# Decoder layer with self-attention, gated cross-attention and mixture-of-experts feed-forward

A Trainium2 kernel in raw Bass, and a series of changes to it. Each change is traced through the code, then its result is given.

The kernel pushes 4096 tokens, as 32 tiles in 8 groups of 4, through self-attention, a gated cross-attention, and a feed-forward with one shared expert and eight routed experts. All five engines run their own streams, and named semaphores with counted waits order them. For routing, DVE computes a slot for every token and choice, Pool scatters 64 tiles of rows into `slots`, and SP loads `slots` back in 71 tiles through eight `xr` buffers. PE turns each tile and multiplies it by the weights of the expert named in `texpi`, ACT applies the Gelu, DVE scales by the gate, and Pool scatters the result into `routed`. Tiles 0 to 23 come from `early_table`, built on the first half's counts, and the rest from `late_table`.

## The inputs

The reference program's inputs, by name, type and shape:

~~~text
x: float32 [64, 64, 128]
ctx_1024: float32 [64, 64, 128]
L0_attn_mask: bool [4, 256]
L0_attn_W_qk: float32 [128, 1024]
L0_attn_W_v: float32 [128, 128]
L0_attn_W_out: float32 [128, 128]
L0_attn_b_out: float32 [128]
L0_attn_conv: float32 [8, 21]
L0_xattn_w_igate: float32 [4, 384]
L0_xattn_b_igate: float32 [4]
L0_xattn_w_fgate: float32 [4, 384]
L0_xattn_b_fgate: float32 [4]
L0_xattn_ln_weight: float32 [128]
L0_ffn_shared_up: float32 [1, 128, 512]
L0_ffn_shared_down: float32 [1, 512, 128]
L0_ffn_routed_up: float32 [8, 128, 512]
L0_ffn_routed_down: float32 [8, 512, 128]
L0_ffn_router_w: float32 [128, 8]
~~~

## The kernel

This version passes the check below. Parts that the changes do not touch are left out, as marked.

~~~python
import concourse.bass as bass
from concourse import mybir
from contextlib import ExitStack
F32 = mybir.dt.float32
F32R = mybir.dt.float32r
BF16 = mybir.dt.bfloat16
I32 = mybir.dt.int32
ALU = mybir.AluOpType
ACT = mybir.ActivationFunctionType
AX = mybir.AxisListType
P = 128
B, S, D = 64, 64, 128
NT = B * S // P
GT = 4
NG = NT // GT
W = GT * P
H, DQ = 8, 64
DV = D // H
MAXPOS = 10
NH, DH = 4, 32
FF, E = 512, 8
FC = FF // P
FILL_TILES = 2 * NT + E
SLOT_TILES = FILL_TILES - 1
EARLY = 24
IN_LOOP = 56
LATE = SLOT_TILES - EARLY
ROW = D + 2
GATE, DEST = D, D + 1
DUMP = 9
REG = B * S + P
NR = NG // 2
RT = 2 * GT
BIG = 1e30
LN_EPS = 1e-5
N_CONST, N_TABLES = 20, 27
class Steps:
    def __init__(self, eng, sem):
        self.eng, self.sem, self.base, self.n = eng, sem, 0, 0
    def __call__(self, ins):
        self.n += 1
        ins.then_inc(self.sem, 1)
        self.eng.wait_ge(self.sem, self.base + self.n)
    def start(self, base):
        self.base, self.n = base, 0
def pause(eng, sem, value, passed):
    eng.wait_ge(sem, value)
    eng.sem_inc(passed, 1)
def spread(ap, shape):
    return ap.unsqueeze(len(shape) - 1).broadcast_to(shape)
def decoder_layer(nc, x, ctx_in, w_qk, w_v, w_out, b_out, conv, w_ig, b_ig, w_fg, b_fg, ln_w,
                  sh_up, sh_down, ro_up, ro_down, router_w, out):
    es = ExitStack()
    def sb(name, shape, dt=F32):
        return es.enter_context(nc.sbuf_tensor(name, shape, dt))
    def sem(name):
        return es.enter_context(nc.semaphore(name))
    pair = es.enter_context(nc.psum_tensor("pair", [P, 2, 512], F32))
    bank = [pair[:, n, :] for n in range(2)]
    bank += [es.enter_context(nc.psum_tensor(f"bank{n}", [P, 512], F32)) for n in range(2, 8)]
# ... lines 61 to 63 left out
    conv_pad = nc.dram_tensor("conv_pad", (H, P), F32, kind="Internal").ap()
    slots = nc.dram_tensor("slots", (E * REG + FILL_TILES * P, ROW), F32, kind="Internal").ap()
    routed = nc.dram_tensor("routed", (2 * B * S + DUMP * P, D), F32, kind="Internal").ap()
    tkr = sb("tkr", [P, NT, ROW])
    tok = tkr[:, :, 0:D]
    x2T = sb("x2T", [P, NT * P])
    wup = sb("wup", [P, E * FF])
    wdn = sb("wdn", [P, E * FC * D])
    sup = sb("sup", [P, FF])
    sdn = sb("sdn", [P, FC, D])
    ident = sb("ident", [P, P])
    identb = sb("identb", [P, P], BF16)
# ... lines 76 to 91 left out
    HR = P // GT
# ... lines 93 to 98 left out
    xT = sb("xT", [P, W])
    zbuf = sb("zbuf", [P, max(H * W, NT * ROW)])
    z = [a[:, 0:H * W].rearrange("p (h w) -> p h w", h=H) for a in (zbuf, wup)]
    tk1 = zbuf[:, 0:NT * ROW].rearrange("p (t r) -> p t r", r=ROW)
    prob = sb("prob", [P, GT, H * S])
    wqk = prob[:, 0:2, :].rearrange("p a b -> p (a b)")
# ... lines 105 to 195 left out
    NX = 8
# ... lines 197 to 219 left out
    def g4(t):
        return bass.ds(t, GT)
    SH_BANK = [0, 1, 7, 3]
    FIN_BANK = [4, 5, 0, 1, 2, 3, 6, 7]
    A_TILES = [(3, g + 1) for g in range(NG - 3)] + [(4, NG - 2), (0, NG - 2), (4, NG - 1)]
    D_TILES = [(1, g + 1) for g in range(NG - 3)] + [(0, NG - 3), (4, NG - 2), (0, NG - 2)]
    def total(t):
        g, k = t // GT, t % GT
        return bank[FIN_BANK[g]][:, k * D:(k + 1) * D]
    def x_bank(g):
        return bank[4 if g == 0 else 0]
    def c_bank(g):
        return bank[5 if g == 0 else 1]
    block = es.enter_context(nc.Block())
    @block.sync
    def _(sp):
        def load_x(g):
            r = slice(g * GT, g * GT + GT)
            if g > 1:
                sp.wait_ge(s["ld_tok"], 16 * (g - 1))
            sp.dma_start(tok[:, r, :], x_tok[:, r, :]).then_inc(s["ld_tok1" if g == 1 else "ld_tok"], 16)
        sp.dma_start(cin[:, :], conv).then_inc(s["ld_conv"], 16)
        load_x(0)
# ... lines 243 to 265 left out
        def context(g):
            if g > 0:
                sp.wait_ge(s["cT_ps"], g)
            sp.dma_start(cs[:, :, :], ctx_tok[:, g * GT:g * GT + GT, :]).then_inc(s["cs_ok"], 16)
# ... lines 270 to 283 left out
        def load_slots(t, n):
            row = sp.value_load(toffi[0:1, bass.ds(t, 1)], min_val=0, max_val=E * REG + (SLOT_TILES - 1) * P)
            sp.dma_start(xr[n][:, :], slots[bass.ds(row, P), :]).then_inc(ld_xr[n], 16)
        def slot_loop(lo, hi):
            with sp.Fori(lo, hi) as i:
                for n in range(NX):
                    sp.wait_ge(sc_y[n % 4], 16 * (2 * i - 1 + n // 4))
                    load_slots(i * NX + n, n)
        sp.wait_ge(s["toff_ok"], 1)
        for b in range(NR // 2):
            sp.wait_ge(scat[b], 16 * 2 * RT)
        for n in range(NX):
            load_slots(n, n)
        sp.wait_ge(s["cnt_ok"], 1)
        for e in range(E):
            row = sp.value_load(padi[0:1, e:e + 1], min_val=0, max_val=E * REG - P)
            sp.dma_start(slots[bass.ds(row, P), :], slots[E * REG + e * P:E * REG + e * P + P, :]).then_inc(s["st_pad"], 16)
        slot_loop(1, EARLY // NX)
        sp.wait_ge(s["toff_ok"], 2)
        sp.wait_ge(s["st_pad"], 16 * E)
        for b in range(NR // 2, NR):
            sp.wait_ge(scat[b], 16 * 2 * RT)
        slot_loop(EARLY // NX, SLOT_TILES // NX)
        for n in range(SLOT_TILES % NX):
            sp.wait_ge(sc_y[n % 4], 16 * (2 * (SLOT_TILES // NX) - 1 + n // 4))
            load_slots(SLOT_TILES - SLOT_TILES % NX + n, n)
        for n in range(4):
            sp.wait_ge(sc_y[n], 16 * len(range(n, SLOT_TILES, 4)))
        for g in range(NG):
            r = slice(g * GT, g * GT + GT)
            if g >= 2:
                sp.wait_ge(ld_y[max(g - 3, 0)], 32)
            for k, y in enumerate((y0, y1)):
                sp.dma_start(y[:, r, :], routed[k * B * S:(k + 1) * B * S, :].rearrange("(p t) d -> p t d", t=NT)[:, r, :])\
                    .then_inc(ld_y[g], 16)
        for g in range(NG):
# ... lines 320 to 325 left out
    def _(pool):
        st = Steps(pool, s["const_p"])
        def x_lo(g, q):
            pool.wait_ge(s["xhi_ok"], g + 1)
            pool.wait_ge(s["z_ps"], H * g)
            pool.wait_ge(s["xT_ok"], g + 1)
            pool.tensor_tensor(xT_lo[:, :], xTp[q][:, :], xT_hi[:, :], ALU.subtract).then_inc(s["xlo_ok"], 1)
        def bias_in(g):
            r = g4(g * GT) if not isinstance(g, int) else slice(g * GT, g * GT + GT)
            pool.wait_ge(s["ld_attn"], 16 * 3)
            pool.wait_ge(s["xT_ps"], g + 1)
# ... lines 337 to 359 left out
        st(pool.iota(io_e[:, :], [[-1, E]], base=E, channel_multiplier=0, allow_small_or_imprecise_dtypes=True))
        st(pool.iota(io_128[:, :], [[P, NT]], base=0, channel_multiplier=0, allow_small_or_imprecise_dtypes=True))
        st(pool.iota(io_reg[:, :], [[REG, E]], base=0, channel_multiplier=0, allow_small_or_imprecise_dtypes=True))
        st(pool.iota(io_full[:, :], [[P, NT]], base=P - 1, channel_multiplier=0, allow_small_or_imprecise_dtypes=True))
        st(pool.iota(io_tau[:, :], [[1, LATE]], base=0, channel_multiplier=0, allow_small_or_imprecise_dtypes=True))
        st(pool.iota(ext[:, :, 0], [[REG, E]], base=0, channel_multiplier=0, allow_small_or_imprecise_dtypes=True))
        st(pool.iota(tkr[:, :, :].bitcast(I32)[:, :, DEST], [[1, NT]], base=0, channel_multiplier=NT))
        bias_in(0)
        x_lo(1, 1)
        bias_in(1)
        st(pool.memset(prefill[:, :, :], 0.0))
        pool.iota(prefill[:, :, :].bitcast(I32)[:, :, DEST], [[P, DUMP]], base=2 * B * S,
                  channel_multiplier=1).then_inc(s["pre_ok"], 1)
        for q in range(2):
            pool.memset(qblk[q][:, :, :, :], 0.0).then_inc(s["qzero_ok"], 1)
        with pool.Fori(1, NG // 2) as i:
            for n in range(2):
                bias_in(2 * i + n)
                x_lo(2 * i + n, n)
        def weighted(g):
            pool.wait_ge(s["h_ok"], 2 * g + 2)
            if g > 0:
                pool.wait_ge(s["res1_ok"], g)
            pool.tensor_tensor(hlw[:, :, :].rearrange("p (k h) d -> p k (h d)", k=GT),
                               hst[g % 2][:, :, :].rearrange("p (k h) d -> p k (h d)", k=GT),
                               lnw[:, :].unsqueeze(1).broadcast_to([P, GT, D]), ALU.mult).then_inc(s["hlw_ok"], 1)
        def scatter(n):
            t, k = n // 2, n % 2
            g = t // GT
            if n % (2 * GT) == 0:
                pool.wait_ge(s["slot_ok"], g // 2 + 1)
                pool.wait_ge(s["tk_ok"], 16 * (g + 1))
            pool.indirect_dma_start(slots, bass.IndirectOffsetOnAxis(ap=slot[:, k, t:t + 1], axis=0),
                                    (tkr, tk1)[k][:, t, :], None).then_inc(scat[g // 2], 16)
        def in_group(g):
            first = 2 * GT * (g - 5)
            pool.wait_ge(s["dd_ps"], GT * g + 1)
            scatter(first)
            pool.wait_ge(s["dd_ps"], GT * g + 2)
            scatter(first + 1)
            pool.wait_ge(s["dd_ps"], GT * g + 3)
            scatter(first + 2)
            pool.wait_ge(s["u_ps"], GT * g + 1)
            scatter(first + 3)
            pool.wait_ge(s["dd_ps"], GT * g + 4)
            scatter(first + 4)
            pool.wait_ge(s["u_ps"], GT * g + 2)
            scatter(first + 5)
            pool.wait_ge(s["lg_ps"], g - 1)
            scatter(first + 6)
            pool.wait_ge(s["u_ps"], GT * g + 4)
            scatter(first + 7)
        def in_shared(g):
            first = 2 * GT * 3 + 2 + 4 * (g - 1)
            pool.wait_ge(s["shu_ps"], FC * g + 2)
            scatter(first)
            pool.wait_ge(s["shu_ps"], FC * g + FC)
            scatter(first + 1)
            pool.wait_ge(s["shk_ps"], 3 * (g - 1) + 2)
            scatter(first + 2)
            pool.wait_ge(s["shd_ps"], g)
            scatter(first + 3)
        pool.wait_ge(s["s_ps"], NT)
        pool.iota(tk1[:, :, :].bitcast(I32)[:, :, DEST], [[1, NT]], base=B * S, channel_multiplier=NT).then_inc(s["iota_ok"], 1)
        pool.wait_ge(s["iota_ok"], 1)
        for g in range(1, NG + 1):
            weighted(g - 1)
            if 5 <= g < NG:
                in_group(g)
        pool.wait_ge(s["x2T_ps"], NG - 1)
        scatter(2 * GT * 3)
        pool.wait_ge(s["lg_ps"], NG - 1)
        scatter(2 * GT * 3 + 1)
        for g in range(1, NG):
            in_shared(g)
        pool.wait_ge(s["shk_ps"], 3 * (NG - 1) + 2)
        scatter(IN_LOOP - 2)
        pool.wait_ge(s["shd_ps"], NG)
        scatter(IN_LOOP - 1)
        def rows_out(t, n):
            pause(pool, s["y_ok"], t + 1, s["passed_pool"])
            pool.indirect_dma_start(routed, bass.IndirectOffsetOnAxis(ap=xr[n][:, :].bitcast(I32)[:, DEST:DEST + 1], axis=0),
                                    yr[n % 4][:, :], None).then_inc(sc_y[n % 4], 16)
        for t in range(2 * NX):
            rows_out(t, t % NX)
            if t % 2 == 0 and IN_LOOP + t // 2 < 2 * NT:
                scatter(IN_LOOP + t // 2)
        with pool.Fori(2, SLOT_TILES // NX) as i:
            for n in range(NX):
                rows_out(NX * i + n, n)
        for n in range(SLOT_TILES % NX):
            rows_out(SLOT_TILES - SLOT_TILES % NX + n, n)
    @block.scalar
    def _(act):
        def x_hi(g, q):
            act.wait_ge(s["xT_ok"], g + 1)
            act.wait_ge(s["z_ps"], H * g)
            act.activation(xT_hi[:, :], xTp[q][:, :], ACT.Copy).then_inc(s["xhi_ok"], 1)
        def x_evac(g, q):
            act.wait_ge(s["xT_ps"], g + 1)
            act.activation(xTp[q][:, :], bank[7][:, :], ACT.Copy).then_inc(s["xT_ok"], 1)
        def z_evac(g, h, q):
            act.wait_ge(s["z_ps"], H * g + h + 1)
            act.activation(z[q][:, h, :], bank[4 + h % 2][:, :], ACT.Copy).then_inc(s["z_ok"], 1)
        def exps(g, k):
            act.wait_ge(s["logit_ok"], GT * g + k + 1)
            act.activation(prob[:, k, :], prob[:, k, :], ACT.Exp).then_inc(s["exp_ok"], 1)
        def pT_evac(g, k):
            act.wait_ge(s["pT_ps"], GT * g + k + 1)
            act.activation(probT[:, :], bank[6][:, :], ACT.Copy).then_inc(s["pT_ok"], 1)
        def oT_evac(g, k):
            act.wait_ge(s["oT_ps"], GT * g + k + 1)
            act.activation(oT[:, :], bank[2 + k % 2][:, 136:136 + P], ACT.Copy).then_inc(s["oT_ok"], 1)
        def rsqrt(mv_sem, need, src, ln_out, ln_sem, r_out, r_sem, count):
            act.wait_ge(mv_sem, need)
            act.activation(ln_out, src, ACT.Ln, bias=eps[:, 0:1]).then_inc(ln_sem, 1)
            act.wait_ge(ln_sem, count)
            act.activation(r_out, ln_out, ACT.Exp, scale=-0.5).then_inc(r_sem, 1)
# ... lines 478 to 485 left out
        def turned_x(g):
            act.wait_ge(s["x1T_ps"], g + 1)
            act.activation(xTp[g % 2][:, :], x_bank(g)[:, :], ACT.Copy).then_inc(s["x1T_ok"], 1)
        def turned_ctx(g):
            act.wait_ge(s["cT_ps"], g + 1)
            act.activation(cT[g % 2][:, :], c_bank(g)[:, :], ACT.Copy).then_inc(s["cT_ok"], 1)
        def queries(g, h):
            r = slice(h * DH, (h + 1) * DH)
            act.activation(qblk[g % 2][r, :, h, :], x_bank(g)[r, :].rearrange("p (n s) -> p n s", s=S),
                           ACT.Copy).then_inc(s["qblk_ok"], 1)
        def values(g):
            act.wait_ge(s["vc_ps"], g + 1)
            act.activation(vals[g % 2][:, :, :, 0:DH], c_bank(g)[:, :].rearrange("p (k h d) -> p k h d", k=GT, h=NH),
                           ACT.Copy).then_inc(s["vals_ok"], 1)
# ... lines 500 to 558 left out
        def rsqrt_a(g):
            rsqrt(s["mv_ok"], GT * g + GT, mv[:, :, 1], lnv[:, :], s["lnv_ok"], rstd[:, :], s["rstd_ok"], g + 1)
# ... lines 561 to 567 left out
        for w in range(2):
            for e in range(2):
                act.activation(wq_cut[0][:, w, :, e, :], wqk_cut[:, w, :, e, :], ACT.Copy,
                               scale=DQ ** -0.5 if w == 0 else 1.0).then_inc(s["wq_ok"], 1)
        act.wait_ge(s["xlo_ok"], 1)
        x_evac(0, 0)
# ... lines 574 to 592 left out
        def x2_keep(g):
            act.wait_ge(s["x2T_ps"], g + 1)
            act.activation(x2T[:, g * W:(g + 1) * W], bank[2][:, :], ACT.Copy).then_inc(s["x2e_ok"], 1)
        def probabilities(r):
            act.wait_ge(s["lmax_ok"], r + 1)
            act.activation(lg[:, :, :], lg[:, :, :], ACT.Exp).then_inc(s["lexp_ok"], 1)
        def floors(g):
            act.wait_ge(s["fl_ps"], g + 1)
            act.activation(floor[g % 2][:, :, :], bank[7][:, 2 * P:3 * P].rearrange("p (k r) -> p k r", k=GT)[:, :, 0:NH],
                           ACT.Copy).then_inc(s["floor_ok"], 1)
        def decays(g, k):
            act.wait_ge(s["dd_ps"], GT * g + k + 1)
            act.activation(decay[:, k % 2, :], bank[3 + k % 2][:, 256:512], ACT.Exp).then_inc(s["decay_ok"], 1)
        def heads_of(j):
            return bank[5 + j][:, 0:264].rearrange("p (n d) -> p n d", d=DH + 1)[:, :, 0:DH]
# ... lines 608 to 613 left out
        def squares(g):
            for j in range(2):
                act.activation(hsq[:, 8 * j:8 * j + 8, :], heads_of(j), ACT.Square).then_inc(s["hsq_ok"], 1)
            act.activation(nsq[:, :], nrm[:, :, :].rearrange("p k h -> p (k h)"), ACT.Square, scale=LN_EPS ** 0.5,
                           bias=neps[:, 0:1]).then_inc(s["nsq_ok"], 1)
# ... lines 619 to 623 left out
        def rsqrt_x(g):
            rsqrt(s["mv1_ok"], GT * g + GT, mv[:, :, 1], lnv[:, :], s["lnv1_ok"], rstd[:, :], s["rstd1_ok"], g + 1)
# ... lines 626 to 666 left out
        def x2_high(g):
            if g >= 2:
                act.wait_ge(s["shu_ps"], FC * (g - 1))
            act.wait_ge(s["x2e_ok"], g + 1)
            act.activation(x2_hi[g % 2], x2T[:, g * W:(g + 1) * W], ACT.Copy).then_inc(s["xhi_ok"], 1)
# ... lines 672 to 685 left out
        def shared_gelu(g):
            for c in range(FC):
                act.wait_ge(s["shu_ps"], FC * g + c + 1)
                act.activation(shT[g % 2][:, c, :], bank[SH_BANK[c]][:, :], ACT.Gelu).then_inc(s["sh_ok"], 1)
        x2_keep(NG - 2)
# ... lines 691 to 703 left out
        def gelu(t, n):
            act.wait_ge(s["up_ps"], t + 1)
            act.activation(hT[:, n % 2, :], bank[2 + n % 2][:, :], ACT.Gelu).then_inc(s["hT_ok"], 1)
# ... lines 707 to 730 left out
    def _(pe):
        mm = pe.matmul
        def warm(n):
            for _ in range(n):
                mm(bank[4][:, 0:P], ident[:, :], ident[:, :], start=True, stop=True)
# ... lines 736 to 755 left out
        def proj(g, k):
            pe.wait_ge(s["oT_ok"], GT * g + k + 1)
            mm(bank[2 + k % 2][:, 264:264 + D], oT[:, :], wo[:, :], start=True, stop=True).then_inc(s["pr_ps"], 1)
        def out_turn(g, k):
            pe.wait_ge(s["o_ok"], GT * g + k + 1)
            pe.transpose(bank[2 + k % 2][:, 136:136 + P], o[:, :], ident[:, :]).then_inc(s["oT_ps"], 1)
# ... lines 762 to 867 left out
        def centred(g):
            for k in range(GT):
                m = mm(c_bank(g)[:, k * P:(k + 1) * P], cT[g % 2][:, k * P:(k + 1) * P], cen[:, :], start=True, stop=True)
            m.then_inc(s["vc_ps"], 1)
        def gates(g):
            pe.wait_ge(s["x1T_ok"], g + 1)
# ... lines 874 to 908 left out
        out_turn(NG - 1, 2)
        pe.wait_ge(s["read_ok"], NT)
        turn_ctx(1)
        heads(NG - 1, 3)
# ... lines 913 to 916 left out
        def floors(g):
            pause(pe, s["emx_ok"], g + 1, s["passed_pe"])
            pe.transpose(bank[7][:, 2 * P:3 * P], emx[:, :], ident[:, :]).then_inc(s["fl_ps"], 1)
# ... lines 920 to 937 left out
        def av(g, k):
            q = g % 2
            if k == 0:
                pe.wait_ge(s["vals_ok"], g + 1)
            if g > 0 and k % 2 == 0:
                pe.wait_ge(s["hsq_ok"], 2 * g - 1 + k // 2)
            pause(pe, s["c_ok"], GT * g + k + 1, s["passed_pe"])
            for h in range(NH):
                for a in range(2):
                    r = slice(a * S, (a + 1) * S)
                    c = (k % 2) * 132 + h * 33
                    m = mm(bank[5 + k // 2][r, c:c + 33], cmat[r, k % 2, h * S:(h + 1) * S],
                           vals[q][r, k, h, :], start=True, stop=True)
            m.then_inc(s["u_ps"], 1)
        def x2_turn(g):
            pe.wait_ge(s["x2_ok"], GT * g + GT)
            if g > 0:
                pe.wait_ge(s["lg_ok"], g)
            if g >= 2:
                pe.wait_ge(s["rk_ok"], min(g // 2, NR - 2) if g < NG - 2 else (g + 1) // 2 - 1)
            for k in range(GT):
                m = pe.transpose(bank[2][:, k * P:(k + 1) * P], tok[:, g * GT + k, :], ident[:, :])
            m.then_inc(s["x2T_ps"], 1)
        def router(g):
            pe.wait_ge(s["x2e_ok"], g + 1)
            for k in range(GT):
                m = mm(bank[2][:, k * E:(k + 1) * E], x2T[:, g * W + k * P:g * W + (k + 1) * P], rw[:, :], start=True, stop=True)
            m.then_inc(s["lg_ps"], 1)
        def ranks(r):
            pe.wait_ge(s["hotb_ok"], r + 1)
            pe.wait_ge(s["lg_ok"], 2 * r + 2 if r != NR - 2 else NG - 1)
            hb = hotb[:, :, :].rearrange("p t e -> p (t e)")
            mm(bank[2][:, 0:RT * E], trib[:, :], hb, start=True, stop=True)
            mm(bank[2][:, RT * E:2 * RT * E], onesb[:, :], hb, start=True, stop=True).then_inc(s["rank_ps"], 1)
        def sh_up_mm(g, chunks=range(FC)):
            for c in chunks:
                if g >= 1:
                    pe.wait_ge(s["sh_ok"], FC * (g - 1) + c + 1)
                if c == 0:
                    pe.wait_ge(s["xlo_ok"], NG + 2 + g)
                u, f = bank[SH_BANK[c]][:, :], slice(c * P, (c + 1) * P)
                mm(u, sup_hi[:, f], x2_hi[g % 2], start=True, stop=False)
                mm(u, sup_lo[:, f], x2_hi[g % 2], start=False, stop=False)
                mm(u, sup_hi[:, f], x2_lo[g % 2], start=False, stop=True).then_inc(s["shu_ps"], 1)
        def group_b(g):
            now, last = 0 <= g < NG, 0 <= g - 2 < NG
# ... lines 984 to 988 left out
            if after:
                gates(g + 1)
            if g >= 4 and g % 2 == 0:
                ranks((g - 4) // 2)
            if after:
                centred(g + 1)
# ... lines 995 to 1000 left out
            if last:
                x2_turn(g - 2)
            if now:
                qk(g, 3)
# ... lines 1005 to 1017 left out
            if g == NG - 1:
                pe.wait_ge(s["c_ok"], NT - 1)
                sh_up_mm(0, [3])
            if last:
                router(g - 2)
            if second:
                turn_x(g + 2)
            if now:
                av(g, 3)
        pe.wait_ge(s["res_ok"], NT + GT)
        for g in range(NG):
            group_b(g)
        def sh_down_mm(g):
            pe.wait_ge(s["sh_ok"], FC * g + FC)
            if g >= 2:
                pe.wait_ge(s["base_ok"], g - 1)
            for k in range(GT):
                for c in range(FC):
                    m = mm(bank[4 + g % 2][:, k * D:(k + 1) * D], shT[g % 2][:, c, k * P:(k + 1) * P], sdn[:, c, :],
                           start=(c == 0), stop=(c == FC - 1))
                m.then_inc(s["shk_ps"] if k < GT - 1 else s["shd_ps"], 1)
        def hot_pe(n):
            for _ in range(n):
                mm(bank[4][:, 0:P], ident[:, :], ident[:, :], start=True, stop=True)
        pe.wait_ge(s["c_ok"], NT)
        hot_pe(8)
        x2_turn(NG - 2)
        hot_pe(12)
        router(NG - 2)
        sh_up_mm(1)
        ranks(NR - 2)
        pe.wait_ge(s["hsq_ok"], 2 * NG)
        sh_down_mm(0)
        sh_up_mm(2)
        x2_turn(NG - 1)
        sh_down_mm(1)
        router(NG - 1)
        sh_up_mm(3)
        sh_down_mm(2)
        ranks(NR - 1)
        for g in range(4, NG):
            sh_up_mm(g)
            sh_down_mm(g - 1)
        def expert(t):
            return pe.value_load(texpi[0:1, bass.ds(t, 1)], min_val=0, max_val=E - 1)
        def turn(t, n, i):
            pe.wait_ge(ld_xr[n % NX], 16 * (i + 1))
            if not (isinstance(t, int) and t < 2):
                pe.wait_ge(s["xrT_ok"], t - 1)
            pe.transpose(bank[n % 2][:, 0:P], xr[n % NX][:, 0:D], ident[:, :]).then_inc(s["xr_ps"], 1)
        def up(t, n):
            pe.wait_ge(s["wst_ok"], t + 1)
            pe.wait_ge(s["xrT_ok"], t + 1)
            if not (isinstance(t, int) and t < 2):
                pe.wait_ge(s["hT_ok"], t - 1)
            for c in range(FC):
                m = mm(bank[2 + n % 2][:, c * P:(c + 1) * P], wst[:, n % 2, c * P:(c + 1) * P], xrT[:, n % 2, :],
                       start=True, stop=True)
            m.then_inc(s["up_ps"], 1)
        def down(t, n):
            e = expert(t)
            pe.wait_ge(s["hT_ok"], t + 1)
            if not (isinstance(t, int) and t < 2):
                pe.wait_ge(s["y_ok"], t - 1)
            for c in range(FC):
                m = mm(bank[6 + n % 2][:, 0:D], hT[:, n % 2, c * P:(c + 1) * P],
                       wdn[:, bass.ds(e * (FC * D) + c * D, D)], start=(c == 0), stop=(c == FC - 1))
            m.then_inc(s["y_ps"], 1)
        def step(t, n, i, lo=True, hi=True):
            if hi:
                turn(t, n, i)
            if (not isinstance(t, int)) or (t >= 1 and t - 1 < SLOT_TILES):
                up(t - 1, n - 1)
            if (not isinstance(t, int)) or (t >= 2 and t - 2 < SLOT_TILES):
                down(t - 2, n - 2)
        def base_in(g):
            if g == 0:
                pe.wait_ge(s["base_ok"], NG)
            if g == 2:
                pe.wait_ge(s["xrT_ok"], SLOT_TILES)
            if g == 4:
                pe.wait_ge(s["hT_ok"], SLOT_TILES)
            if g == 6:
                pe.wait_ge(s["y_ok"], SLOT_TILES)
            mm(bank[FIN_BANK[g]][:, :], ident[:, :], tok[:, g * GT:g * GT + GT, :], start=True, stop=False, skip_group_check=True)
        def sums(g):
            r = slice(g * GT, g * GT + GT)
            pe.wait_ge(ld_y[g], 32)
            mm(bank[FIN_BANK[g]][:, :], ident[:, :], y0[:, r, :], start=False, stop=False, skip_group_check=True)
            mm(bank[FIN_BANK[g]][:, :], ident[:, :], y1[:, r, :], start=False, stop=True, skip_group_check=True).then_inc(s["tot_ps"], 1)
        pe.wait_ge(s["sh_ok"], FC * NG)
        sh_down_mm(NG - 1)
        pe.wait_ge(s["toff_ok"], 1)
        turn(0, 0, 0)
        turn(1, 1, 0)
        pe.wait_ge(s["ld_wup"], 16)
        pe.wait_ge(s["ld_wdn"], 16)
        for t in range(NX):
            step(t, t, 0, hi=t >= 2)
        with pe.Fori(1, EARLY // NX) as i:
            for n in range(NX):
                step(i * NX + n, n, i)
        pe.wait_ge(s["toff_ok"], 2)
        with pe.Fori(EARLY // NX, SLOT_TILES // NX) as i:
            for n in range(NX):
                step(i * NX + n, n, i)
        for t in range(SLOT_TILES - SLOT_TILES % NX, SLOT_TILES + 2):
            step(t, t, t // NX, hi=t < SLOT_TILES)
        for g in range(NG):
            base_in(g)
        for g in range(NG):
            sums(g)
    @block.vector
    def _(dve):
        tt, tsc, stt = dve.tensor_tensor, dve.tensor_scalar, dve.scalar_tensor_tensor
        dve.sem_inc(s["res_ok"], GT)
        dve.sem_inc(s["pT_ok"], 1)
        st = Steps(dve, s["vsteps"])
        dve.wait_ge(s["ld_conv"], 16)
        lo = S - 1 - MAXPOS
        nn = 2 * MAXPOS + 1
        dve.tensor_copy(cpad[:, lo:lo + nn], cin[:, :]).then_inc(s["cpad_ok"], 1)
        dve.tensor_copy(cpad[:, 0:lo], cin[:, 0:1].broadcast_to([H, lo])).then_inc(s["cpad_ok"], 1)
        dve.tensor_copy(cpad[:, lo + nn:P], cin[:, nn - 1:nn].broadcast_to([H, P - lo - nn])).then_inc(s["cpad_ok"], 1)
        st(dve.memset(eps[:, :], LN_EPS))
        st(dve.memset(onesb[:, :], 1.0))
        st(dve.memset(one8[:, :], 1.0))
        st(dve.memset(vblk[:, :, :, :], 0.0))
# ... lines 1146 to 1149 left out
        for w in range(2):
            for e in range(2):
                dve.wait_ge(s["wq_ok"], 2 * w + e + 1)
                stt(wq_cut[1][:, w, :, e, :], wqk_cut[:, w, :, e, :], DQ ** -0.5 if w == 0 else 1.0, wq_cut[0][:, w, :, e, :],
                    ALU.mult, ALU.subtract).then_inc(s["wqlo_ok"], 1)
        for q in range(2):
# ... lines 1156 to 1211 left out
        A_STEPS = 2 * GT
        def x1_out(g):
            layernorm(g, s["mv_ok"], s["rstd_ok"], res, tok[:, g4(g * GT), :], s["x1_ok"])
            dve.wait_ge(s["x1_ok"], GT * g + GT)
        ist = Steps(dve, s["igsteps"])
        I_STEPS = 4
# ... lines 1218 to 1263 left out
        def score(g, k):
            t = GT * g + k
            dve.wait_ge(s["decay_ok"], t + 1)
            if t >= 2:
                dve.wait_ge(s["u_ps"], t - 1)
            stt(cmat[:, k % 2, :], bank[3 + k % 2][:, 0:256], DH ** -0.5, decay[:, k % 2, :],
                ALU.mult, ALU.mult).then_inc(s["c_ok"], 1)
        def normaliser(g):
            dve.wait_ge(s["u_ps"], GT * g + GT)
            dve.wait_ge(s["floor_ok"], g + 1)
            for j in range(2):
# ... lines 1275 to 1279 left out
            stt(nrm[:, :, :], floor[g % 2][:, :, :], 1e11, nrm[:, :, :], ALU.min, ALU.max).then_inc(s["nrm_ok"], 1)
        def logits_out(g):
            if g >= 2 and g % 2 == 0:
                dve.wait_ge(s["hotb_ok"], g // 2)
            pause(dve, s["lg_ps"], g + 1, s["passed_dve"])
            dve.tensor_copy(lg[:, (g % 2) * GT:(g % 2) * GT + GT, :], bank[2][:, 0:GT * E].rearrange("p (k e) -> p k e", k=GT)).then_inc(s["lg_ok"], 1)
# ... lines 1286 to 1290 left out
        def residual_b(g):
            dve.wait_ge(s["hrs_ok"], g + 1)
            dve.wait_ge(s["hlw_ok"], g + 1)
            tt(hlw[:, :, :], hlw[:, :, :], spread(hrs[:, :], [P, GT * NH, DH]), ALU.mult).then_inc(s["hn_ok"], 1)
            dve.wait_ge(s["hn_ok"], g + 1)
            h3 = hlw[:, :, :].rearrange("p (k h) d -> p k (h d)", k=GT)
            tt(res[:, :, :], h3, tok[:, g4(g * GT), :], ALU.add).then_inc(s["res1_ok"], 1)
            dve.wait_ge(s["res1_ok"], g + 1)
        def moments_b(g):
            for k in range(GT):
                m = dve.bn_stats(stats[:, k, :], res[:, k, :])
            m.then_inc(s["lnd_ok"], 1)
            pause(dve, s["lnd_ok"], g + 1, s["passed_dve"])
            for k in range(GT):
                dve.bn_aggr(mv[:, k, :], stats[:, k, :]).then_inc(s["mv1_ok"], 1)
        def x2_out(g):
            layernorm(g, s["mv1_ok"], s["rstd1_ok"], res, tok[:, g * GT:g * GT + GT, :], s["x2_ok"])
# ... lines 1308 to 1310 left out
        def route_logits(b):
            dve.wait_ge(s["lg_ok"], 2 * b + 2)
            r(dve.tensor_reduce(m8[:, :], lg[:, :, :], AX.X, ALU.max))
            tt(lg[:, :, :], lg[:, :, :], spread(m8[:, :], full), ALU.subtract).then_inc(s["lmax_ok"], 1)
        def route_choice(b):
            dve.wait_ge(s["lexp_ok"], b + 1)
            if b > 0:
                dve.wait_ge(s["rank_ps"], b)
                dve.wait_ge(s["slot_ok"], b)
            r(stt(cand[:, :, :], lg[:, :, :], 1.0, first_expert, ALU.is_equal, ALU.mult))
            r(dve.tensor_reduce(m8[:, :], cand[:, :, :], AX.X, ALU.max))
            r(tt(hot[:, 0, :, :], cand[:, :, :], spread(m8[:, :], full), ALU.is_equal))
            r(dve.tensor_reduce(psum_e[:, :], lg[:, :, :], AX.X, ALU.add))
            r(stt(lg[:, :, :], hot[:, 0, :, :], -2.0, lg[:, :, :], ALU.mult, ALU.add))
            r(dve.tensor_reduce(p2nd[:, :], lg[:, :, :], AX.X, ALU.max))
            r(tt(cand[:, :, :], lg[:, :, :], spread(p2nd[:, :], full), ALU.is_equal))
            r(tt(cand[:, :, :], cand[:, :, :], first_expert, ALU.mult))
            r(dve.tensor_reduce(m8[:, :], cand[:, :, :], AX.X, ALU.max))
            r(tt(hot[:, 1, :, :], cand[:, :, :], spread(m8[:, :], full), ALU.is_equal))
            tt(hotb[:, :, :], hot[:, 0, :, :], hot[:, 1, :, :], ALU.add).then_inc(s["hotb_ok"], 1)
            c = slice(b * RT, b * RT + RT)
            r(dve.reciprocal(tkr[:, c, GATE], psum_e[:, :]))
            r(tt(tk1[:, c, GATE], p2nd[:, :], tkr[:, c, GATE], ALU.mult))
        def rank_out(b):
            dve.wait_ge(s["rank_ps"], b + 1)
            dve.tensor_copy(rk[:, :, :, :].rearrange("p k t e -> p (k t e)"), bank[2][:, 0:2 * RT * E]).then_inc(s["rk_ok"], 1)
        def route_slots(b):
            dve.wait_ge(s["rk_ok"], b + 1)
            fl = lambda a: a[:, :, :].rearrange("p e t -> p (e t)")
            r(dve.tensor_copy(ext[:, :, 1:RT + 1], rk[:, 1, :, :].rearrange("p t e -> p e t")))
            r(dve.tensor_tensor_scan(fl(cume), fl(segm), fl(ext), 0.0, ALU.mult, ALU.add))
            r(dve.tensor_copy(ext[:, :, 0], cume[:, :, RT]))
            r(tt(sl[:, :, :], rk[:, 0, :, :], cume[:, :, 0:RT].rearrange("p e t -> p t e"), ALU.add))
            r(tt(sel[:, :, :, :], sl[:, :, :].unsqueeze(1).broadcast_to([P, 2, RT, E]), hot[:, :, :, :], ALU.mult))
            r(dve.tensor_reduce(slotf[:, :, :], sel[:, :, :, :], AX.X, ALU.add))
            dve.tensor_copy(slot[:, :, b * RT:b * RT + RT], slotf[:, :, :]).then_inc(s["slot_ok"], 1)
        def tiles_of(rows, edge):
            r(tt(cnt[:, :], rows, io_reg[:, :], ALU.subtract))
            r(tt(gt[:, :, :], spread(cnt[:, :], [1, E, NT]), edge[:, :].unsqueeze(1).broadcast_to([1, E, NT]), ALU.is_gt))
            r(dve.tensor_reduce(ntile[:, :], gt[:, :, :], AX.X, ALU.add))
        def table(lo, n, tau):
# ... lines 1352 to 1358 left out
            r(stt(toff[:, 0:n], tau[:, 0:n], float(P), toff[:, 0:n], ALU.mult, ALU.add))
            dve.tensor_copy(toffi[:, to], toff[:, 0:n]).then_inc(s["toff_ok"], 1)
        def half_counts():
            dve.wait_ge(s["slot_ok"], NR // 2)
            r(dve.tensor_copy(half[:, :], cume[0:1, :, RT]))
        def early_table():
# ... lines 1365 to 1367 left out
            r(dve.memset(capf[:, 0:1], 0.0))
            r(tsc(capf[:, 1:E + 1], ctile[:, :], float(EARLY), None, ALU.min))
            r(dve.memset(used[:, E:E + 1], 0.0))
            r(tt(used[:, 0:E], capf[:, 1:E + 1], capf[:, 0:E], ALU.subtract))
            r(tt(more[:, :], used[:, 1:E + 1], used[:, 0:E], ALU.subtract))
            r(tsc(tau0[:, :], io_tau[:, :], used[:, 0:1], None, ALU.add))
            table(0, EARLY, io_tau)
        def late_table():
            dve.wait_ge(s["slot_ok"], NR)
            last = cume[0:1, :, RT]
            dve.tensor_copy(padi[:, :], last).then_inc(s["cnt_ok"], 1)
# ... lines 1379 to 1382 left out
            r(tsc(skip[:, :], ntile[:, :], float(P), float(REG), ALU.mult, ALU.add))
            dve.wait_ge(s["toff_ok"], 1)
            table(EARLY, LATE, tau0)
        def base(g):
            dve.wait_ge(s["shd_ps"], g + 1)
            dve.wait_ge(scat[g // 2], 16 * 2 * RT)
            dve.wait_ge(s["tk_ok"], 16 * (g + 1))
            tg = tok[:, g * GT:g * GT + GT, :]
            stt(tg, tg, 2.0, bank[4 + g % 2][:, :].rearrange("p (k d) -> p k d", k=GT),
                ALU.mult, ALU.add).then_inc(s["base_ok"], 1)
        def group_b(g):
            now, before, last, after = 0 <= g < NG, 0 <= g - 1 < NG, 0 <= g - 2 < NG, 0 <= g + 1 < NG
            placed, chosen = g >= 4 and g % 2 == 0, g >= 3 and g % 2 == 1
            if now:
                score(g, 0)
# ... lines 1398 to 1404 left out
                score(g, 1)
            if after:
                front(g + 1)
            if now:
                score(g, 2)
            if before:
                residual_b(g - 1)
            if now:
                score(g, 3)
            if before:
                moments_b(g - 1)
            if last:
                logits_out(g - 2)
            if chosen:
                route_logits((g - 3) // 2)
            if now:
                normaliser(g)
            if g == NG - 1:
                x2_out(g - 1)
                variance(g)
            if chosen:
                route_choice((g - 3) // 2)
            if placed:
                route_slots((g - 4) // 2)
                if (g - 4) // 2 == NR // 2 - 1:
                    half_counts()
        def x2_low(g):
            dve.wait_ge(s["xhi_ok"], NG + 2 + g)
            if g >= 2:
                dve.wait_ge(s["shu_ps"], FC * (g - 1))
            tt(x2_lo[g % 2], x2T[:, g * W:(g + 1) * W], x2_hi[g % 2], ALU.subtract).then_inc(s["xlo_ok"], 1)
        dve.wait_ge(s["const_p"], N_TABLES)
        for g in range(NG):
            group_b(g)
            if g == 2:
                dve.wait_ge(s["xhi_ok"], NG + 1)
                tt(sup_lo[:, :], sup[:, :], sup_hi[:, :], ALU.subtract).then_inc(s["xlo_ok"], 1)
            if g == NG - 3:
                x2_low(0)
            if g == NG - 1:
                x2_low(1)
        logits_out(NG - 2)
        residual_b(NG - 1)
        moments_b(NG - 1)
        x2_low(2)
        rank_out(NR - 2)
        route_slots(NR - 2)
        x2_out(NG - 1)
        base(0)
        logits_out(NG - 1)
        route_logits(NR - 1)
        x2_low(3)
        base(1)
        route_choice(NR - 1)
        x2_low(4)
        base(2)
        rank_out(NR - 1)
        x2_low(5)
        route_slots(NR - 1)
        base(3)
        x2_low(6)
        early_table()
        base(4)
        x2_low(7)
        late_table()
        base(5)
        def x_out(t, n):
            dve.wait_ge(s["xr_ps"], t + 1)
            dve.tensor_copy(xrT[:, n % 2, :], bank[n % 2][:, 0:P]).then_inc(s["xrT_ok"], 1)
        def w_out(t, n):
            e = dve.value_load(texpi[0:1, bass.ds(t, 1)], min_val=0, max_val=E - 1)
            if not (isinstance(t, int) and t < 2):
                pause(dve, s["up_ps"], t - 1, s["passed_dve"])
            dve.tensor_copy(wst[:, n % 2, :], wup[:, bass.ds(e * FF, FF)]).then_inc(s["wst_ok"], 1)
        def y_out(t, n, times):
            dve.wait_ge(s["y_ps"], t + 1)
            if not (isinstance(t, int) and t < 4):
                dve.wait_ge(sc_y[n % 4], 16 * times)
            tsc(yr[n % 4][:, :], bank[6 + n % 2][:, 0:D], xr[n % NX][:, GATE:GATE + 1], None,
                ALU.mult).then_inc(s["y_ok"], 1)
        def step(t, n, i):
            known = isinstance(t, int)
            if not known or 2 <= t < SLOT_TILES:
                w_out(t, n)
                x_out(t, n)
            if not known or (t >= 2 and t - 2 < SLOT_TILES):
                y_out(t - 2, n - 2, (t - 2) // 4 if known else 2 * i + (n - 2) // 4)
        dve.wait_ge(s["ld_wup"], 16)
        dve.wait_ge(s["toff_ok"], 2)
        w_out(0, 0)
        w_out(1, 1)
        x_out(0, 0)
        x_out(1, 1)
        for t in range(2, NX):
            step(t, t, 0)
        with dve.Fori(1, EARLY // NX) as i:
            for n in range(NX):
                step(i * NX + n, n, i)
        base(NG - 2)
        base(NG - 1)
        with dve.Fori(EARLY // NX, SLOT_TILES // NX) as i:
            for n in range(NX):
                step(i * NX + n, n, i)
        for t in range(SLOT_TILES - SLOT_TILES % NX, SLOT_TILES + 2):
            step(t, t, t // NX)
        def statistics(g):
            dve.wait_ge(s["tot_ps"], g + 1)
# ... lines 1512 to 1515 left out
            m.then_inc(s["stat_ok"], 1)
            pause(dve, s["stat_ok"], NT + g + 1, s["passed_dve"])
            for k in range(GT):
                dve.bn_aggr(mvf[:, g * GT + k, :], stats[:, k, :]).then_inc(s["mv2_ok"], 1)
        def shifts(g):
            r = slice(g * GT, g * GT + GT)
            dve.wait_ge(s["rstd2_ok"], g + 1)
            stt(shift[:, r], mvf[:, r, 0], -1.0, rstdf[:, r], ALU.mult, ALU.mult).then_inc(s["shift_ok"], 1)
# ... lines 1524 to 1542 left out
_INS = ['x', 'ctx_1024', 'L0_attn_W_qk', 'L0_attn_W_v', 'L0_attn_W_out', 'L0_attn_b_out', 'L0_attn_conv',
        'L0_xattn_w_igate', 'L0_xattn_b_igate', 'L0_xattn_w_fgate', 'L0_xattn_b_fgate', 'L0_xattn_ln_weight',
        'L0_ffn_shared_up', 'L0_ffn_shared_down', 'L0_ffn_routed_up', 'L0_ffn_routed_down', 'L0_ffn_router_w']
def kernel(**inputs):
    import numpy as _np
    import concourse.bacc as _bacc
    from concourse import mybir as _mybir
    from concourse.bass_utils import run_bass_kernel_spmd as _run
    nc = _bacc.Bacc("TRN2", target_bir_lowering=False, num_devices=1)
    arrays, args = {}, []
    for name in _INS:
        a = _np.ascontiguousarray(inputs[name])
        arrays[f"in_{name}"] = a
        args.append(nc.dram_tensor(f"in_{name}", a.shape, _mybir.dt.from_np(a.dtype), kind="ExternalInput").ap())
    out = nc.dram_tensor("out_x", (64, 64, 128), _mybir.dt.float32, kind="ExternalOutput").ap()
# ... lines 1558 to 1561 left out
~~~

## The check

Each version is built for the chip and then run in the instruction-level simulator with its race detector on. The run must end, and the outputs must be finite and agree with the reference within bounds. A version can fail by a data race (a PSUM bank conflict among them), a semaphore race, a deadlock, NaN or inf, wrong values, a read of memory that it has not written, or a refusal by the build. The simulator fills memory that was never written with NaN and refuses most reads of bytes that still belong to an earlier tile.

## Change 1, to the kernel above

~~~diff
--- before.py
+++ after.py
@@ -1044,17 +1044,17 @@
         x2_turn(NG - 2)
         hot_pe(12)
         router(NG - 2)
+        ranks(NR - 2)
         sh_up_mm(1)
-        ranks(NR - 2)
         pe.wait_ge(s["hsq_ok"], 2 * NG)
         sh_down_mm(0)
+        x2_turn(NG - 1)
         sh_up_mm(2)
-        x2_turn(NG - 1)
+        router(NG - 1)
         sh_down_mm(1)
-        router(NG - 1)
         sh_up_mm(3)
+        ranks(NR - 1)
         sh_down_mm(2)
-        ranks(NR - 1)
         for g in range(4, NG):
             sh_up_mm(g)
             sh_down_mm(g - 1)
@@ -1105,20 +1105,16 @@
             pe.wait_ge(ld_y[g], 32)
             mm(bank[FIN_BANK[g]][:, :], ident[:, :], y0[:, r, :], start=False, stop=False, skip_group_check=True)
             mm(bank[FIN_BANK[g]][:, :], ident[:, :], y1[:, r, :], start=False, stop=True, skip_group_check=True).then_inc(s["tot_ps"], 1)
+        pe.wait_ge(s["toff_ok"], 1)
         pe.wait_ge(s["sh_ok"], FC * NG)
-        sh_down_mm(NG - 1)
-        pe.wait_ge(s["toff_ok"], 1)
         turn(0, 0, 0)
         turn(1, 1, 0)
+        sh_down_mm(NG - 1)
         pe.wait_ge(s["ld_wup"], 16)
         pe.wait_ge(s["ld_wdn"], 16)
         for t in range(NX):
             step(t, t, 0, hi=t >= 2)
-        with pe.Fori(1, EARLY // NX) as i:
-            for n in range(NX):
-                step(i * NX + n, n, i)
-        pe.wait_ge(s["toff_ok"], 2)
-        with pe.Fori(EARLY // NX, SLOT_TILES // NX) as i:
+        with pe.Fori(1, SLOT_TILES // NX) as i:
             for n in range(NX):
                 step(i * NX + n, n, i)
         for t in range(SLOT_TILES - SLOT_TILES % NX, SLOT_TILES + 2):
~~~

On PE, the change issues the late `x2_turn`, `router` and `ranks` calls earlier, puts the first two `turn` calls before `sh_down_mm(NG - 1)`, and merges the slot loops without the second `toff_ok` wait. Two things are to be checked: whether the late `texpi` entries are written before PE's `expert` loads them, and whether every wait in the new PE order is met by work not queued behind it.

`expert` reads entry 24 and later from step 26 on. In step 1 `up` of tile 0 waits for `wst_ok` 1, which `w_out(0, 0)` gives after `dve.wait_ge(s["toff_ok"], 2)`. Between them lie 24 steps of nine PE instructions, 216 against the 64-deep queue that the Trainium skill's TensorE page states. So `late_table` has ended before those loads. The merged trips, 1 to 7, are the former 1 to 2 and 3 to 7.

`ranks(NR - 2)` needs `hotb_ok` 3 from DVE's `group_b(7)` and `lg_ok` 7 from `logits_out(NG - 2)`, issued right after `x2_low(1)`, which `sh_up_mm(1)` awaits too. `x2_turn(NG - 1)` needs `rk_ok` 3 and `x2_ok` 32; ahead of `x2_out(NG - 1)`, `x2_low(2)` asks for `shu_ps` 4. `ranks(NR - 1)` needs `route_choice(NR - 1)`, behind `base(1)`, fed by `sh_down_mm(1)`.

The first `turn` calls need `early_table`, behind `base(3)` and `shd_ps` 4, and `scat[1]`, whose index 31 needs `shu_ps` 12. PE issues each of these sources before its waiter.

Verdict: it passes the check.

Result: the version passed the check.

## Change 2, to the kernel above

~~~diff
--- before.py
+++ after.py
@@ -23,7 +23,7 @@
 FILL_TILES = 2 * NT + E
 SLOT_TILES = FILL_TILES - 1
 EARLY = 24
-IN_LOOP = 56
+AHEAD, IN_LOOP = 25, 57
 LATE = SLOT_TILES - EARLY
 ROW = D + 2
 GATE, DEST = D, D + 1
@@ -392,25 +392,29 @@
             pool.indirect_dma_start(slots, bass.IndirectOffsetOnAxis(ap=slot[:, k, t:t + 1], axis=0),
                                     (tkr, tk1)[k][:, t, :], None).then_inc(scat[g // 2], 16)
         def in_group(g):
-            first = 2 * GT * (g - 5)
+            first = 7 * (g - 5)
             pool.wait_ge(s["dd_ps"], GT * g + 1)
             scatter(first)
             pool.wait_ge(s["dd_ps"], GT * g + 2)
             scatter(first + 1)
+            if g < NG - 1:
+                pool.wait_ge(s["vc_ps"], g + 2)
+            else:
+                pool.wait_ge(s["shu_ps"], 2)
+            scatter(first + 2)
             pool.wait_ge(s["dd_ps"], GT * g + 3)
-            scatter(first + 2)
-            pool.wait_ge(s["u_ps"], GT * g + 1)
             scatter(first + 3)
             pool.wait_ge(s["dd_ps"], GT * g + 4)
             scatter(first + 4)
-            pool.wait_ge(s["u_ps"], GT * g + 2)
+            pool.wait_ge(s["u_ps"], GT * g + 3)
             scatter(first + 5)
-            pool.wait_ge(s["lg_ps"], g - 1)
+            if g == NG - 1:
+                pool.wait_ge(s["shu_ps"], FC)
+                scatter(first + 7)
+            pool.wait_ge(s["u_ps"], GT * g + 4)
             scatter(first + 6)
-            pool.wait_ge(s["u_ps"], GT * g + 4)
-            scatter(first + 7)
         def in_shared(g):
-            first = 2 * GT * 3 + 2 + 4 * (g - 1)
+            first = AHEAD + 4 * (g - 1) + (1 if g > 2 else 0)
             pool.wait_ge(s["shu_ps"], FC * g + 2)
             scatter(first)
             pool.wait_ge(s["shu_ps"], FC * g + FC)
@@ -427,12 +431,19 @@
             if 5 <= g < NG:
                 in_group(g)
         pool.wait_ge(s["x2T_ps"], NG - 1)
-        scatter(2 * GT * 3)
+        scatter(AHEAD - 3)
         pool.wait_ge(s["lg_ps"], NG - 1)
-        scatter(2 * GT * 3 + 1)
+        scatter(AHEAD - 2)
+        pool.wait_ge(s["shu_ps"], FC + 1)
+        scatter(AHEAD - 1)
         for g in range(1, NG):
             in_shared(g)
-        pool.wait_ge(s["shk_ps"], 3 * (NG - 1) + 2)
+            if g == 2:
+                pool.wait_ge(s["lg_ps"], NG)
+                scatter(AHEAD + 8)
+        pool.wait_ge(s["shk_ps"], 3 * (NG - 1) + 1)
+        scatter(IN_LOOP - 3)
+        pool.wait_ge(s["shk_ps"], 3 * (NG - 1) + 3)
         scatter(IN_LOOP - 2)
         pool.wait_ge(s["shd_ps"], NG)
         scatter(IN_LOOP - 1)
@@ -440,11 +451,11 @@
             pause(pool, s["y_ok"], t + 1, s["passed_pool"])
             pool.indirect_dma_start(routed, bass.IndirectOffsetOnAxis(ap=xr[n][:, :].bitcast(I32)[:, DEST:DEST + 1], axis=0),
                                     yr[n % 4][:, :], None).then_inc(sc_y[n % 4], 16)
-        for t in range(2 * NX):
+        for t in range(EARLY):
             rows_out(t, t % NX)
-            if t % 2 == 0 and IN_LOOP + t // 2 < 2 * NT:
-                scatter(IN_LOOP + t // 2)
-        with pool.Fori(2, SLOT_TILES // NX) as i:
+            if t % 3 == 0 and IN_LOOP + t // 3 < 2 * NT:
+                scatter(IN_LOOP + t // 3)
+        with pool.Fori(EARLY // NX, SLOT_TILES // NX) as i:
             for n in range(NX):
                 rows_out(NX * i + n, n)
         for n in range(SLOT_TILES % NX):
~~~

The change respreads Pool's `scatter` calls over `in_group`, `in_shared` and `rows_out`, with new waits and index offsets, and unrolls `rows_out` through `EARLY`. Two things are to be checked: whether `scatter` receives each index below `2 * NT` exactly once, after its group's `slot_ok` and `tk_ok` waits, and whether each `scat` count can be reached before `base` and SP block the work that Pool awaits.

`in_group` issues 0–6, 7–13 and 14–20, plus 21 for `NG - 1`. Then come 22 to 24, `in_shared` 25–32, the extra call 33, `in_shared` 34–53, the tail 54 to 56, and 57–63 at every third row; `t` 21 would give 64 and is skipped. The one swap, 21 before 20, leaves each multiple of eight first in its group, so its `slot_ok` and `tk_ok` waits lead. Each index occurs once, and each `scat` gets 16 increments of 16.

PE's group `g` needs nothing of Pool later than `weighted(g - 1)`, issued before `in_group(g)`. Index 15, last of `scat[0]`, awaits `dd_ps` 30, which `score` already requires through `decay_ok`. Index 31 awaits `shk_ps` 5 from `sh_down_mm(1)`, which needs no `base_ok`. Index 47 awaits `shu_ps` 28; `sh_up_mm(6)` needs `x2_low(6)`, ahead of `base(4)`. Index 63 follows row 18 at `y_ok` 19, and DVE gives 22 before `base(NG - 2)`. SP needs `scat[3]` only from tile 24 on.

Verdict: it passes the check.

Result: the version passed the check.

## Change 3, on top of change 2

~~~diff
--- before.py
+++ after.py
@@ -1437,8 +1437,6 @@
                 route_choice((g - 3) // 2)
             if placed:
                 route_slots((g - 4) // 2)
-                if (g - 4) // 2 == NR // 2 - 1:
-                    half_counts()
         def x2_low(g):
             dve.wait_ge(s["xhi_ok"], NG + 2 + g)
             if g >= 2:
@@ -1454,13 +1452,13 @@
                 x2_low(0)
             if g == NG - 1:
                 x2_low(1)
-        logits_out(NG - 2)
         residual_b(NG - 1)
         moments_b(NG - 1)
-        x2_low(2)
+        logits_out(NG - 2)
         rank_out(NR - 2)
         route_slots(NR - 2)
         x2_out(NG - 1)
+        x2_low(2)
         base(0)
         logits_out(NG - 1)
         route_logits(NR - 1)
~~~

The change removes the `half_counts()` call from the vector engine's `group_b` and moves `logits_out(NG - 2)` and `x2_low(2)` later in the sequence that follows. Two things are to be checked: whether `lg_ok` and `xlo_ok` reach the values PE awaits in `ranks(NR - 2)` and `sh_up_mm(2)` without a cycle, and whether `half` holds the first half's counts when `early_table` runs.

`ranks(NR - 2)` awaits `lg_ok` 7 from `logits_out(NG - 2)`, which needs `lg_ps` 7 from `router(NG - 2)`, two calls earlier on PE. `residual_b(NG - 1)`, now ahead of it, needs `hlw_ok` 8; Pool's `weighted` gives that after `in_group(7)`, whose `u_ps` 32 and `shu_ps` 4 come from PE's `group_b(7)`. `sh_up_mm(2)` awaits `xlo_ok` 12 from `x2_low(2)`, now behind `rank_out(NR - 2)`, which `ranks(NR - 2)` feeds from earlier on PE. These waits point backwards on PE.

`half_counts` holds the store `r(dve.tensor_copy(half[:, :], cume[0:1, :, RT]))`. Its call ran in `group_b(6)`, where `(g - 4) // 2 == NR // 2 - 1`. The diff deletes that call and leaves the definition uncalled. The later `route_slots` calls rewrite `cume` and store nothing in `half`.

DVE then reaches `early_table()`, after `x2_low(6)`, and takes the first half's counts from `half`, eight values that nothing has written. The simulator refuses that read; a chip would build the early table from whatever those bytes hold.

Verdict: it reads memory that it has not written, or goes out of bounds.

Result: the version read memory that it had not written, or went out of bounds.

~~~text
RuntimeError: Attempt to read data for sbuf tensor half (id: 122) accessed memory that's uninitialized
~~~

## Change 4, on top of change 2

~~~diff
--- before.py
+++ after.py
@@ -408,9 +408,6 @@
             scatter(first + 4)
             pool.wait_ge(s["u_ps"], GT * g + 3)
             scatter(first + 5)
-            if g == NG - 1:
-                pool.wait_ge(s["shu_ps"], FC)
-                scatter(first + 7)
             pool.wait_ge(s["u_ps"], GT * g + 4)
             scatter(first + 6)
         def in_shared(g):
~~~

The change removes from Pool's `in_group` the branch for `g == NG - 1` that waited for `shu_ps` to reach `FC` and called `scatter(first + 7)`. Two things are to be checked: whether the remaining Pool waits order each later `scatter` after the data it reads, and whether the remaining `scatter` calls bring `scat[1]` to the `16 * 2 * RT` that SP and `base` await.

Each `scatter` reads a column of `slot` and a row block of `tkr` or `tk1`, and its data waits are `slot_ok` and `tk_ok`, taken at indices divisible by eight. Index 16, `first + 2` for `g` 7, and index 24 keep those waits. The deleted `shu_ps` wait ordered no such data, so the first place holds.

For `g` 7, `first` is 14, so the deleted call was index 21: tile 10, choice 1, counted in `scat[1]`. The remaining calls give 16 to 20 and 22 to 31, fifteen DMAs, so `scat[1]` stops at 240 against `16 * 2 * RT`, 256.

DVE blocks in `base(2)` on `scat[1]`, with `x2_low(5)` and `early_table()` behind it. PE passes `sh_up_mm(4)` and `sh_down_mm(3)`, whose `base_ok` wait is 2, then stops in `sh_up_mm(5)` on `xlo_ok` 15, owed by `x2_low(5)`. Pool stops in `in_shared(5)` on `shu_ps` 22, and ACT's `shared_gelu(5)` on `shu_ps` 21, both owed by PE. SP waits for `toff_ok` 1. No stream can move.

Verdict: it deadlocks.

Result: the version deadlocked.

~~~text
DeadlockException: Deadlock detected!
simulate(): machine quiescent with 33 timeline(s) still parked — deadlock:
  core 0 I-1214: parked on SemWait { wait: SyncWait { sync_type: semaphore, id: 207, ant_name: Some("shu_ps"), wait_mode: sem_ge_imm, wait_value: Some(22), wait_reg: None }, receive_overhead_ns: 8 }
  core 0 I-132: parked on SemWait { wait: SyncWait { sync_type: semaphore, id: 203, ant_name: Some("toff_ok"), wait_mode: sem_ge_imm, wait_value: Some(1), wait_reg: None }, receive_overhead_ns: 0 }
  core 0 I-2397: parked on SemWait { wait: SyncWait { sync_type: semaphore, id: 207, ant_name: Some("shu_ps"), wait_mode: sem_ge_imm, wait_value: Some(21), wait_reg: None }, receive_overhead_ns: 8 }
[cut]
~~~

## Change 5, on top of change 2

~~~diff
--- before.py
+++ after.py
@@ -1055,17 +1055,17 @@
         x2_turn(NG - 2)
         hot_pe(12)
         router(NG - 2)
+        ranks(NR - 2)
         sh_up_mm(1)
-        ranks(NR - 2)
         pe.wait_ge(s["hsq_ok"], 2 * NG)
         sh_down_mm(0)
+        x2_turn(NG - 1)
         sh_up_mm(2)
-        x2_turn(NG - 1)
+        router(NG - 1)
         sh_down_mm(1)
-        router(NG - 1)
         sh_up_mm(3)
+        ranks(NR - 1)
         sh_down_mm(2)
-        ranks(NR - 1)
         for g in range(4, NG):
             sh_up_mm(g)
             sh_down_mm(g - 1)
@@ -1116,20 +1116,16 @@
             pe.wait_ge(ld_y[g], 32)
             mm(bank[FIN_BANK[g]][:, :], ident[:, :], y0[:, r, :], start=False, stop=False, skip_group_check=True)
             mm(bank[FIN_BANK[g]][:, :], ident[:, :], y1[:, r, :], start=False, stop=True, skip_group_check=True).then_inc(s["tot_ps"], 1)
+        pe.wait_ge(s["toff_ok"], 1)
         pe.wait_ge(s["sh_ok"], FC * NG)
-        sh_down_mm(NG - 1)
-        pe.wait_ge(s["toff_ok"], 1)
         turn(0, 0, 0)
         turn(1, 1, 0)
+        sh_down_mm(NG - 1)
         pe.wait_ge(s["ld_wup"], 16)
         pe.wait_ge(s["ld_wdn"], 16)
         for t in range(NX):
             step(t, t, 0, hi=t >= 2)
-        with pe.Fori(1, EARLY // NX) as i:
-            for n in range(NX):
-                step(i * NX + n, n, i)
-        pe.wait_ge(s["toff_ok"], 2)
-        with pe.Fori(EARLY // NX, SLOT_TILES // NX) as i:
+        with pe.Fori(1, SLOT_TILES // NX) as i:
             for n in range(NX):
                 step(i * NX + n, n, i)
         for t in range(SLOT_TILES - SLOT_TILES % NX, SLOT_TILES + 2):
~~~

On PE, the change advances the late `x2_turn`, `router` and `ranks` calls, places the first two `turn` calls before `sh_down_mm(NG - 1)`, and merges the slot loops under one `toff_ok` wait. Two things are to be checked: whether Pool's `scatter` waits and PE's `ld_xr` waits are all reachable in the new order, and whether `expert` reads late `texpi` entries only after `late_table` writes them.

SP's first loads follow `toff_ok` 1 and 256 on `scat[0]` and `scat[1]`. Index 31, last of `scat[1]`, awaits `shk_ps` 5 from `sh_down_mm(1)`. `early_table` stands behind `base(3)` and `x2_low(6)`, which need `shd_ps` 4 and `shu_ps` 20. PE issues all of these before `turn(0, 0, 0)`. Pool's `shk_ps` 22 and 24 and `shd_ps` 8 come from `sh_down_mm(NG - 1)`, now behind the turns, but are taken at indices 54 to 56, so no scatter counted in `scat[0]` to `scat[2]` waits on them. `sh_ok` 32 still precedes the turns, so banks 0 and 1 are free.

The `turn` of tile 24 awaits a load behind `scat[3]`. Index 63 follows row 18 at `y_ok` 19; PE has by then issued `down` through tile 21, enough for `y_ok` 22.

`expert` reads entry 24 in step 26. Step 1's `up` awaits `wst_ok` 1 from `w_out(0, 0)`, which DVE issues after `dve.wait_ge(s["toff_ok"], 2)`. The 216 PE instructions between exceed the 64-deep queue of the Trainium skill's TensorE page, so `late_table` has finished.

Verdict: it passes the check.

Result: the version passed the check.
